# A change to a kernel

A Trainium2 kernel in raw Bass. Each change is traced through the code before it is run; then its result is given, and at the end why.

## The inputs

The reference program's inputs, by name, type and shape:

~~~text
x: float32 [4, 512, 512]
ctx_1024: float32 [4, 512, 256]
g_xattn: float32 [2]
g_ffn: float32 [2]
L0_xattn_in_proj_w: float32 [512, 256]
L0_xattn_conv_w: float32 [512, 1, 4]
L0_xattn_conv_b: float32 [512]
L0_xattn_x_proj_w: float32 [48, 512]
L0_xattn_dt_proj_w: float32 [512, 16]
L0_xattn_dt_proj_b: float32 [512]
L0_xattn_A_log: float32 [512, 16]
L0_xattn_D: float32 [512]
L0_ffn_w1: float32 [2048, 512]
L0_ffn_w2: float32 [512, 2048]
L1_xattn_Wq: float32 [128, 256]
L1_xattn_bq: float32 [128]
L1_xattn_Wk: float32 [128, 256]
L1_xattn_bk: float32 [128]
L1_ffn_proj1: float32 [2048, 512]
L1_ffn_proj1_bias: float32 [2048]
L1_ffn_proj2: float32 [512, 2048]
L1_ffn_proj2_bias: float32 [512]
L1_ffn_gate_w: float32 [512, 8]
~~~

## The kernel

This version passes the check below. Parts that the changes do not touch are left out, as marked.

~~~python
from contextlib import ExitStack
import numpy as np
import concourse.bass as bass
from concourse import mybir
F32 = mybir.dt.float32
BF16 = mybir.dt.bfloat16
ALU = mybir.AluOpType
ACT = mybir.ActivationFunctionType
AX = mybir.AxisListType
P = 128
B = 4
L = 512
D = 512
C = 256
FF = 2048
NS = 16
R = 16
TAPS = 4
T = L // P
J = D // P
KC = C // P
FT = FF // P
FC = FF // 512
HALF = 2
W = HALF * L
HN = NS * (J // HALF)
SCANBUFS = 3
DECAYBUFS = 3
RING = 4
PAD = TAPS - 1
LN_EPS = 1e-5
Q_EPS = 1e-5
MAGIC = 1.5 * 2.0 ** 23
SLOTS = 15
PC_CONVW, PC_CONVB, PC_DTB, PC_D, PC_ALOG = 0, TAPS, TAPS + 1, TAPS + 2, TAPS + 3
PC_N = TAPS + 3 + NS
SCAN_SLOTS = {4: (0, None), 5: (1, 2), 6: (3, 4), 7: (5, 6), 8: (7, 8), 9: (9, 10), 10: (11, 12), 11: (13, 14), 12: (15, None)}
QK_SLOT = 5
ATT_SLOTS = {6: 0, 7: 1, 8: 2, 9: 3}
ATT_LAST_SLOT = 10
ZSTAT_SLOT = 10
ZS_SLOT = 12
GATE_SLOT = 13
QUANT_SLOT = 14
WEIGHT_SLOTS = (({3: (0, 1), 4: (2,), 5: (3,)}, {6: (0, 1), 7: (2, 3)}),
                ({9: (0, 1), 10: (2, 3)}, {11: (0, 1), 12: (2, 3)}))
SUM_BANKS = (4, 5)
DT_BANKS = (0, 1, 5, 6)
FFN_UP = {5: (None, 0), **{6 + i: (2 * i + 1, 2 * i + 2) for i in range(FT // 2 - 1)}, 13: (FT - 1, None)}
FFN_DOWN = {6: (0, None), **{7 + i: (2 * i + 1, 2 * i + 2) for i in range(FT // 2 - 1)}, 14: (None, FT - 1)}
def state_at(slot, which):
    return SCAN_SLOTS[slot][which] if slot in SCAN_SLOTS else None
class Tally:
    def __init__(self, sem, per):
        self.sem, self.per, self.n = sem, per, 0
    def start(self):
        assert self.n in (0, self.per), (self.n, self.per)
        self.n = 0
    def link(self, eng, b, ins):
        self.n += 1
        ins.then_inc(self.sem, 1)
        eng.wait_ge(self.sem, b * self.per + self.n)
def program(nc, x_d, ctxT_d, ipw_d, xpw_d, dtw_d, pch_d, w1_d, w2_d, wqk_d, bqk_d, ffn_d, b1_d, b2_d, gate_d,
            ident_d, identb_d, pick_d, out_d):
    with ExitStack() as ctx:
        def sb(name, shape, dt=F32):
            return ctx.enter_context(nc.sbuf_tensor(name, shape, dt))
        def sem(name):
            return ctx.enter_context(nc.semaphore(name))
        banks = [ctx.enter_context(nc.psum_tensor(f"bank{i}", [P, 512], F32)) for i in range(8)]
        ident = sb("ident", [P, P])
# ... lines 72 to 74 left out
        expo = sb("expo", [P, 3])
# ... lines 76 to 88 left out
        wstat = sb("wstat", [P, 2, 4])
# ... lines 90 to 97 left out
        work = sb("work", [P, SCANBUFS, HALF, L])
# ... lines 99 to 111 left out
        stage = sb("stage", [P, 4 * FF])
        h = [stage[:, i * FF:(i + 1) * FF] for i in range(2)]
        xb = stage[:, 2 * FF:3 * FF].rearrange("p (t d) -> p t d", t=T)
        xnT = stage[:, 3 * FF:4 * FF].rearrange("p (k l) -> p k l", k=J)
        hq = sb("hq", [P, FF], BF16)
        hqT = sb("hqT", [P, FT, P], BF16)
        xn = sb("xn", [P, 2, D])
        hT = sb("hT", [P, 4, L])
        sptmp = (work[:, 2, :, :], hT[:, 0:HALF, :])
        zs = (xn, qk)
        fst = sb("fst", [P, T, 24])
        bf_bank = [banks[i][:, :].bitcast(BF16) for i in range(8)]
        s_first = sem("s_first")
        s_const = sem("s_const")
        s_stage = sem("s_stage")
        s_ctx = sem("s_ctx")
        s_x = sem("s_x")
        s_ring = [sem(f"s_ring{i}") for i in range(RING)]
        s_out = sem("s_out")
        s_stored = sem("s_stored")
        s_ones = sem("s_ones")
        s_aneg = sem("s_aneg")
        s_gates = sem("s_gates")
        s_b2 = sem("s_b2")
        s_wsq = sem("s_wsq")
        s_wmean = sem("s_wmean")
        s_wms = sem("s_wms")
        s_wstat = sem("s_wstat")
        s_wscaled = sem("s_wscaled")
        s_wclip = sem("s_wclip")
        s_wq = sem("s_wq")
# ... lines 143 to 166 left out
        s_hc = sem("s_hc")
        s_acc = sem("s_acc")
        s_sum = sem("s_sum")
# ... lines 170 to 213 left out
        pool_s = Tally(sem("pool_s"), 0)
# ... lines 215 to 230 left out
        carried = {e: sem(f"s_carried_{e}") for e in ("dve", "pool")}
        def carry_wait(eng, name):
            eng.sem_inc(carried[name], 1)
        block = ctx.enter_context(nc.Block())
        @block.sync
        def _(sp):
            def load_ring(slot, f):
                sp.dma_start(ring[:, slot, :], ffn_d[f]).then_inc(s_ring[slot], 16)
            sp.dma_start(ctxT[:], ctxT_d[0].rearrange("(k p) l -> p k l", p=P)).then_inc(s_ctx, 16)
            for dst, src in first_consts:
                sp.dma_start(dst, src).then_inc(s_first, 16)
            for dst, src in consts:
                sp.dma_start(dst, src).then_inc(s_const, 16)
            sp.dma_start(xres[:], x_d[0].rearrange("(t p) d -> p t d", p=P)).then_inc(s_x, 16)
            sp.dma_start(stage[:].rearrange("p (k f) -> p k f", k=J),
                         w1_d.rearrange("(k p) f -> p k f", p=P)).then_inc(s_stage, 16)
            for f in range(RING):
                load_ring(f, f)
            sp.wait_ge(s_wq, 4)
            sp.dma_start(stage[:].rearrange("p (k f) -> p k f", k=FT),
                         w2_d.rearrange("(k p) f -> p k f", p=P)).then_inc(s_stage, 16)
            def load_context(b):
                sp.wait_ge(s_qkmm, (b - 1) * 2 + 2)
                sp.dma_start(ctxT[:], ctxT_d[b].rearrange("(k p) l -> p k l", p=P)).then_inc(s_ctx, 16)
            def run(b, more, context_after):
                if more:
                    sp.wait_ge(s_x2, b * T + T)
                    sp.dma_start(xres[:], x_d[b + 1].rearrange("(t p) d -> p t d", p=P)).then_inc(s_x, 16)
                for f in range(FT):
                    if more or f + RING < FT:
                        sp.wait_ge(s_fmm2, b * FT + f + 1)
                        load_ring(f % RING, (f + RING) % FT)
                    if f == FT // 2 and context_after:
                        load_context(b + 2)
                for t in range(T):
                    sp.wait_ge(s_x4, b * T + t + 2)
                    sp.dma_start(out_d[b, t * P:(t + 1) * P, :], xb[:, t, :]).then_inc(s_out, 16)
                sp.wait_ge(s_out, (b + 1) * T * 16)
                sp.sem_inc(s_stored, 1)
            sp.sem_inc(s_stored, 1)
# ... lines 271 to 274 left out
            run(B - 1, False, False)
            sp.wait_ge(s_out, B * T * 16)
        @block.tensor
        def _(pe):
            def scan_bcast(b, n, i):
                if n == 0 and i == 0:
                    pe.wait_ge(s_split, b + 1)
                    pe.wait_ge(s_spmax, b * J + J)
                else:
                    pe.wait_ge(s_bcc, b * 2 * NS + 2 * n + i)
                pe.matmul(banks[0][:], pick[:, i * NS + n:i * NS + n + 1].broadcast_to([P, P]), xd3[:],
                          start=True, stop=True).then_inc(s_bc, 1)
            def bcast_next(b, slot, which, i):
                n = state_at(slot, which)
                if n is not None and n + 1 < NS:
                    scan_bcast(b, n + 1, i)
            def sum_half(slot, which):
                n = state_at(slot, which)
                if n is not None:
                    pe.wait_ge(s_hc, 2 * n + 2)
                    for q in range(HALF):
                        last = pe.matmul(banks[SUM_BANKS[q]][:], ident[:], work[:, (2 * n + 1) % SCANBUFS, q, :],
                                         start=n == 0, stop=n == NS - 1)
                    last.then_inc(s_sum, 1)
            def att_transpose(b, j):
                pe.wait_ge(s_eprob, b * J + j + 1)
                for k in range(J):
                    last = pe.transpose(banks[1][:, k * P:(k + 1) * P], ex[:, k * P:(k + 1) * P], ident[:])
                last.then_inc(s_eT, 1)
            def project(b, prev, j):
                if j == 0:
                    pe.wait_ge(s_ctx, b * 16 + 16)
                    if prev is not None:
                        pe.wait_ge(s_x1, prev * T + T)
                elif j == 1 and prev is not None:
                    pe.wait_ge(s_qT, prev * T + T)
# ... lines 311 to 316 left out
            def low_rank(b):
                pe.wait_ge(s_u, b + 1)
                for j in range(J):
                    last = pe.matmul(banks[0][:], xpw[:, j, :], u[:, j, :], start=j == 0, stop=j == J - 1)
                last.then_inc(s_xdbl, 1)
            def step_sizes(b, prev):
                pe.wait_ge(s_xd, b + 1)
                if prev is not None:
                    pe.wait_ge(s_gelu, prev * T * FC + T * FC)
                for j in range(J):
                    pe.matmul(banks[DT_BANKS[j]][:], dtw[:, j * P:(j + 1) * P], xd[0:R, :],
                              start=True, stop=True).then_inc(s_dtmm, 1)
            def qk_products(b, prev, i):
                if i:
                    pe.wait_ge(s_qk, b * 2 + 1)
                for k in range(KC):
                    last = pe.matmul(banks[1][:], wqk[:, k, i, :], ctxT[:, k, :], start=k == 0, stop=k == KC - 1)
                last.then_inc(s_qkmm, 1)
            def energies(b, j):
                if j:
                    pe.wait_ge(s_att, b * J + j)
                else:
                    pe.wait_ge(s_qk, b * 2 + 2)
                pe.matmul(banks[1][:], qk[:, 0, j * P:(j + 1) * P], qk[:, 1, :],
                          start=True, stop=True).then_inc(s_emm, 1)
            def gate_transposes(b, ts):
                for t in ts:
                    if t == 0:
                        pe.wait_ge(s_y, b * 2 + 2)
                        pe.wait_ge(s_att, b * J + J)
                    if t >= 2:
                        pe.wait_ge(s_x1, b * T + t - 1)
                    for j in range(J):
                        last = pe.transpose(banks[(t + 1) % 2][:, j * P:(j + 1) * P], u[:, j, t * P:(t + 1) * P], ident[:])
                    last.then_inc(s_yT, 1)
            def q_transposes(b, ts):
                for t in ts:
                    pe.wait_ge(s_q1, b * T + t + 1)
                    if t:
                        pe.wait_ge(s_qT, b * T + t)
                    else:
                        pe.wait_ge(s_x1, b * T + T - 1)
                    for k in range(J):
                        last = pe.transpose(bf_bank[1][:, k * P:(k + 1) * P], q1[:, t % 2, k * P:(k + 1) * P], identb[:])
                    last.then_inc(s_q1T, 1)
# ... lines 362 to 373 left out
            def down1(b, t):
                pe.wait_ge(s_ev0, b * T + t + 1)
                pe.wait_ge(s_ev1, b * T + t + 1)
                if t:
                    pe.wait_ge(s_x2, b * T + t)
                for f in range(FT):
                    last = pe.matmul(banks[7][:], hqT[:, f, :], w2q[:, f, :], start=f == 0, stop=f == FT - 1)
                last.then_inc(s_mm2, 1)
# ... lines 382 to 396 left out
            def norm_transpose(b, i):
                bank = 3 if i < T else 2 + i % 2
                pe.wait_ge(s_xn, b * 2 * T + i + 1)
                if i < T:
                    pe.wait_ge(s_ev1, b * T + min(i + 2, T))
                if i == T - 1:
                    pe.wait_ge(s_xnTc, b * 2 * T + T - 1)
                if i == T:
                    pe.wait_ge(s_ev0, b * T + T)
                if i > T:
                    pe.wait_ge(s_xnTc, b * 2 * T + i - 1)
                for k in range(J):
                    last = pe.transpose(banks[bank][:, k * P:(k + 1) * P], xn[:, i % 2, k * P:(k + 1) * P], ident[:])
                last.then_inc(s_xnT, 1)
# ... lines 411 to 421 left out
            def f_up(b, f):
                if f is None:
                    return
                if f >= 2:
                    pe.wait_ge(s_fgelu, b * FT + f - 1)
                else:
                    pe.wait_ge(s_xnTc, b * 2 * T + 2 * T)
                pe.wait_ge(s_ring[f % RING], (b * (FT // RING) + f // RING + 1) * 16)
                for k in range(J):
                    last = pe.matmul(banks[2 + f % 2][:], ring[:, f % RING, k * P:(k + 1) * P], xnT[:, k, :],
                                     start=k == 0, stop=k == J - 1)
                last.then_inc(s_fmm1, 1)
            def f_down(b, f):
                if f is None:
                    return
                pe.wait_ge(s_fgelu, b * FT + f + 1)
                if f == 0:
                    pe.wait_ge(s_x3, b * T + T)
                for t in range(T):
                    last = pe.matmul(banks[4 + t][:], hT[:, f % 4, t * P:(t + 1) * P], ring[:, f % RING, D:2 * D],
                                     start=f == 0, stop=f == FT - 1)
                last.then_inc(s_fmm2, 1)
# ... lines 444 to 474 left out
            def pass_(b, scans, rest=True):
                m, prev = (b + 1, b) if rest else (0, None)
                for slot in range(SLOTS):
# ... lines 478 to 516 left out
                        bcast_next(m, slot, 0, 1)
                        if slot in ATT_SLOTS:
                            energies(m, ATT_SLOTS[slot])
                        if slot == QK_SLOT:
                            qk_products(m, prev, 1)
                    if rest:
                        if slot == 4:
                            norm_transpose(b, 5)
                        if slot == 5:
                            norm_transpose(b, 7)
                        f_up(b, ups[1])
                    else:
                        sum_half(slot, 0)
                    if scans:
                        bcast_next(m, slot, 1, 0)
                        if slot == GATE_SLOT:
                            gate_transposes(m, (2, 3))
                    if rest:
                        f_down(b, downs[0])
                    if scans:
                        bcast_next(m, slot, 1, 1)
                        if slot == QUANT_SLOT:
                            q_transposes(m, (0, 1))
                    if rest:
                        f_down(b, downs[1])
                    else:
                        sum_half(slot, 1)
                    if scans and slot == QUANT_SLOT:
                        q_transposes(m, (2, 3))
            def weights(slot):
                if slot == 5:
                    weight_mean(0)
                if slot == 10:
                    weight_mean(1)
            def weight_mean(i):
                pe.wait_ge(s_wsq, 4 * i + 4)
                for c in range(4):
                    last = pe.matmul(banks[3][:, i:i + 1], ones[:], wsum[:, i, c:c + 1], start=c == 0, stop=c == 3)
                last.then_inc(s_wmean, 1)
            pe.wait_ge(s_first, first_wait)
            pass_(None, True, rest=False)
            pe.wait_ge(s_wq, 8)
            with pe.Fori(0, B - 1) as i:
                pass_(i, True)
            pass_(B - 1, False)
        @block.scalar
        def _(act):
            def copy_bc(b, n, i):
                dst = (bcast, ccast)[i]
                act.wait_ge(s_bc, b * 2 * NS + 2 * n + i + 1)
                if n >= 2:
                    if i:
                        act.wait_ge(s_hc, b * HN + 2 * (n - 1))
                    else:
                        act.wait_ge(s_dbu, b * NS + n - 1)
                        act.wait_ge(s_dbuP, b * NS + n - 1)
                act.activation(dst[:, n % 2, :], banks[0][:], ACT.Copy).then_inc(s_bcc, 1)
            def copy_next(b, slot, which, i):
                n = state_at(slot, which)
                if n is not None and n + 1 < NS:
                    copy_bc(b, n + 1, i)
            def decay_half(b, s):
                if s >= DECAYBUFS:
                    act.wait_ge(s_scan, b * HN + s - DECAYBUFS + 1)
                n, p = divmod(s, 2)
                if n == 0:
                    act.wait_ge(s_dt, b * 2 + p + 1)
                for q in range(HALF):
                    last = act.activation(decay[:, s % DECAYBUFS, q, 1:], dt[:, p * HALF + q, 1:], ACT.Exp,
                                          scale=a_neg[:, p * HALF + q, n:n + 1])
                last.then_inc(s_decay, 1)
            def decays(b, slot, which):
                n = state_at(slot, which)
                if n is not None:
                    if n == 0:
                        decay_half(b, 0)
                    for s in (2 * n + 1, 2 * n + 2):
                        if s < HN:
                            decay_half(b, s)
            def project_copy(b, prev, j):
                act.wait_ge(s_inproj, b * J + j + 1)
                if j >= 2:
                    act.wait_ge(s_conv, b * J + j - 1)
                elif prev is not None and j == 0:
                    act.wait_ge(s_y, prev * 2 + 2)
                    act.wait_ge(s_yT, prev * T + T)
                act.activation(xpad[:, j % 2, PAD:], banks[j % 2][:], ACT.Copy)
                act.activation(u[:, j, :], banks[j % 2][:], ACT.Identity, scale=pch[:, j, TAPS - 1:TAPS],
                               bias=pch[:, j, PC_CONVB:PC_CONVB + 1]).then_inc(s_inprojc, 1)
            def silu_u(b):
                act.wait_ge(s_conv, b * J + J)
                act.activation(u[:], u[:], ACT.Silu).then_inc(s_u, 1)
            def low_rank_copy(b, prev):
                act.wait_ge(s_xdbl, b + 1)
                if prev is not None:
                    act.wait_ge(s_bc, prev * 2 * NS + 2 * NS)
                act.activation(xd[:], banks[0][:], ACT.Copy)
                act.activation(xd3[:], banks[0][:], ACT.Copy).then_inc(s_xd, 1)
# ... lines 615 to 629 left out
            def first_copy(b, prev, i):
                if i:
                    act.wait_ge(s_split, b + 1)
                elif prev is not None:
                    act.wait_ge(s_dbu, prev * NS + NS)
                    act.wait_ge(s_dbuP, prev * NS + NS)
                copy_bc(b, 0, i)
# ... lines 637 to 658 left out
            def att_copy(b, prev, j):
                act.wait_ge(s_eT, b * J + j + 1)
                if prev is not None:
                    act.wait_ge(s_xm, prev * T + T)
                act.activation(attT[:, :, j * P:(j + 1) * P], banks[1][:].rearrange("p (k m) -> p k m", k=J),
                               ACT.Copy).then_inc(s_att, 1)
            def qk_copy(b, prev, i):
                act.wait_ge(s_qkmm, b * 2 + i + 1)
                act.activation(qk[:, i, :], banks[1][:], ACT.Identity, bias=bqk[:, i:i + 1]).then_inc(s_qk, 1)
            def energy_exp(b, j):
                act.wait_ge(s_emax, b * J + j + 1)
                if j:
                    act.wait_ge(s_eT, b * J + j)
                act.activation(ex[:], banks[1][:], ACT.Exp, bias=ast[:, j, 0:1],
                               accum_out=ast[:, j, 1:2]).then_inc(s_eexp, 1)
            def gates_silu(b):
                act.wait_ge(s_emm, b * J + J)
                for j in range(J):
                    act.wait_ge(s_zrs, b * J + j + 1)
                    act.activation(zs[j // HALF][:, j % HALF, :], xres[:, j, :], ACT.Silu, scale=zst[:, j, 9:10],
                                   bias=zst[:, j, 10:11]).then_inc(s_zs, 1)
            def q_copy(b, ts):
                for t in ts:
                    act.wait_ge(s_q1T, b * T + t + 1)
                    act.activation(qT[:, :, t * P:(t + 1) * P],
                                   bf_bank[1][:, 0:J * P].rearrange("p (k l) -> p k l", k=J),
                                   ACT.Copy).then_inc(s_qT, 1)
            def gelu1(b, t):
                for c in range(FC):
                    g = t * FC + c
                    act.wait_ge(s_mm1, b * T * FC + g + 1)
                    if c == 0 and t >= 2:
                        act.wait_ge(s_hq, b * T + t - 1)
                    act.activation(h[t % 2][:, c * 512:(c + 1) * 512], banks[4 + g % 3][:], ACT.Gelu,
                                   scale=mst[:, t, 13:14]).then_inc(s_gelu, 1)
            def norm_copy(b, i):
                act.wait_ge(s_xnT, b * 2 * T + i + 1)
                t = i % T
                if i >= T:
                    act.wait_ge(s_xm, b * T + t + 1)
                bank = 3 if i < T else 2 + i % 2
                act.activation(xnT[:, :, t * P:(t + 1) * P], banks[bank][:].rearrange("p (k l) -> p k l", k=J),
                               ACT.Copy).then_inc(s_xnTc, 1)
            def h_copy(b, t):
                act.wait_ge(s_hqT, b * 2 * T + 2 * t + 1)
                if t:
                    act.wait_ge(s_mm2, b * T + t)
                act.activation(hqT[:, 0:FT // 2, :], bf_bank[2].rearrange("p (f l) -> p f l", l=P),
                               ACT.Copy).then_inc(s_ev0, 1)
                act.wait_ge(s_hqT, b * 2 * T + 2 * t + 2)
                act.activation(hqT[:, FT // 2:, :], bf_bank[3].rearrange("p (f l) -> p f l", l=P),
                               ACT.Copy).then_inc(s_ev1, 1)
            def f_gelu(b, f):
                act.wait_ge(s_fmm1, b * FT + f + 1)
                if f >= 4:
                    act.wait_ge(s_fmm2, b * FT + f - 3)
                act.activation(hT[:, f % 4, :], banks[2 + f % 2][:], ACT.Gelu, bias=b1[:, f:f + 1]).then_inc(s_fgelu, 1)
            def pass_(b, scans, rest=True):
                m, prev = (b + 1, b) if rest else (0, None)
# ... lines 718 to 765 left out
                            norm_copy(b, 7)
                        for f in FFN_UP.get(slot, ()):
                            if f is not None:
                                f_gelu(b, f)
                    if scans:
                        copy_next(m, slot, 1, 0)
                        decays(m, slot, 1)
                        if slot == ZS_SLOT:
                            gates_silu(m)
                        copy_next(m, slot, 1, 1)
                        if slot == QUANT_SLOT:
                            q_copy(m, range(T))
            def weights(slot):
                for i, (squares, rounds) in enumerate(WEIGHT_SLOTS):
                    if slot in squares:
                        square(i, squares[slot])
                    if slot in rounds:
                        for c in rounds[slot]:
                            scale(i, c)
                        for c in rounds[slot]:
                            quantise(i, c)
            def set_up():
                act.wait_ge(s_const, const_wait)
                act.activation(gates[:], gates[:], ACT.Tanh).then_inc(s_gates, 1)
                act.activation(a_neg[:], pch[:, :, PC_ALOG:], ACT.Exp).then_inc(s_aneg, 1)
                act.wait_ge(s_aneg, 1)
                act.activation(a_neg[:], a_neg[:], ACT.Copy, scale=-1.0).then_inc(s_aneg, 1)
                act.wait_ge(s_aneg, 2)
                act.wait_ge(s_gates, 1)
            def square(i, cs):
                junk = (w1q if i == 0 else w2q)[:].rearrange("p a b -> p (a b)")
                act.wait_ge(s_stage, 16 * (i + 1))
                for c in cs:
                    act.activation(junk[:, c * FF:(c + 1) * FF], stage[:, c * FF:(c + 1) * FF], ACT.Square,
                                   accum_out=wsum[:, i, c:c + 1]).then_inc(s_wsq, 1)
            def scale(i, c):
                w = stage[:, c * FF:(c + 1) * FF]
                act.wait_ge(s_wstat, i + 1)
                act.activation(w, w, ACT.Identity, scale=wstat[:, i, 1:2], bias=expo[:, 2:3]).then_inc(s_wscaled, 1)
            def quantise(i, c):
                dst = (w1q if i == 0 else w2q)[:].rearrange("p a b -> p (a b)")
                act.wait_ge(s_wclip, 4 * i + c + 1)
                act.activation(dst[:, c * FF:(c + 1) * FF], stage[:, c * FF:(c + 1) * FF], ACT.Copy,
                               bias=-MAGIC).then_inc(s_wq, 1)
            act.wait_ge(s_first, first_wait)
            pass_(None, True, rest=False)
            with act.Fori(0, B - 1) as i:
                pass_(i, True)
            pass_(B - 1, False)
        @block.vector
        def _(dve):
            def half_step(b, prev, n, p):
                s = 2 * n + p
                js = slice(p * HALF, (p + 1) * HALF)
                w3 = work[:, s % SCANBUFS, :, :]
                flat = w3.rearrange("p a l -> p (a l)")
                if p == 0:
                    dve.wait_ge(s_bcc, b * 2 * NS + 2 * n + 1)
                    if s >= SCANBUFS and prev is None:
                        dve.wait_ge(s_sum, (s - SCANBUFS + 1) // 2)
                    elif s >= SCANBUFS:
                        dve.wait_ge(s_acc, b * HN + s - SCANBUFS + 1)
                    dve.tensor_tensor(w3, du[:, js, :], bcast[:, n % 2, :].unsqueeze(1).broadcast_to([P, HALF, L]),
                                      ALU.mult).then_inc(s_dbu, 1)
                    dve.wait_ge(s_dbu, b * NS + n + 1)
                else:
                    dve.wait_ge(s_dbuP, b * NS + n + 1)
                dve.wait_ge(s_decay, b * HN + s + 1)
                dve.tensor_tensor_scan(flat, decay[:, s % DECAYBUFS, :, :].rearrange("p a l -> p (a l)"), flat, 0.0,
                                       ALU.mult, ALU.add).then_inc(s_scan, 1)
                dve.wait_ge(s_scan, b * HN + s + 1)
                dve.wait_ge(s_bcc, b * 2 * NS + 2 * n + 2)
                dve.tensor_tensor(w3, w3, ccast[:, n % 2, :].unsqueeze(1).broadcast_to([P, HALF, L]),
                                  ALU.mult).then_inc(s_hc, 1)
            def convolve(b, j):
                if j == 0:
# ... lines 842 to 850 left out
            def split(b):
                dve.wait_ge(s_xd, b + 1)
                tmp = x1n
                dve_p.link(dve, b, dve.tensor_tensor(tmp, xd[:], xd3[:], ALU.subtract))
                dve_p.link(dve, b, dve.tensor_copy(xd3[64:128, :], tmp[64:128, :]))
                dve_p.link(dve, b, dve.tensor_tensor(tmp[96:128, :], tmp[96:128, :], xd3[96:128, :], ALU.subtract))
                dve.tensor_copy(xd3[96:128, :], tmp[96:128, :]).then_inc(s_split, 1)
            def softplus_max(b):
                for j in range(J):
                    dve.wait_ge(s_spabs, b * J + j + 1)
                    dve.tensor_scalar(dt[:, j, :], banks[DT_BANKS[j]][:], pch[:, j, PC_DTB:PC_DTB + 1], 0.0,
                                      ALU.add, ALU.max).then_inc(s_spmax, 1)
            def softplus_tmp(b):
                for p in range(2):
                    dve.wait_ge(s_spexp, b * 2 + p + 1)
                    dve.tensor_scalar(sptmp[p], work[:, p, :, :], 1.0, -1.0, ALU.add, ALU.add).then_inc(s_sptmp, 1)
            def softplus_sum(b, p):
                js = slice(p * HALF, (p + 1) * HALF)
                dve.wait_ge(s_log, b * 2 + p + 1)
                dve.wait_ge(s_spln, b * 2 + p + 1)
                dve_p.link(dve, b, dve.tensor_tensor(sptmp[p], sptmp[p], du[:, js, :], ALU.add))
                dve.tensor_tensor(dt[:, js, :], dt[:, js, :], sptmp[p], ALU.add).then_inc(s_dt, 1)
                dve.wait_ge(s_dt, b * 2 + p + 1)
                dve.tensor_tensor(du[:, js, :], dt[:, js, :], u[:, js, :], ALU.mult).then_inc(s_du, 1)
# ... lines 875 to 904 left out
            def half(b, prev, slot, which, p):
                if state_at(slot, which) is not None:
                    half_step(b, prev, state_at(slot, which), p)
            def energy_max(b, slot):
                if slot in ATT_SLOTS:
                    j = ATT_SLOTS[slot]
                    dve.wait_ge(s_emm, b * J + j + 1)
                    dve.tensor_reduce(ast[:, j, 0:1], banks[1][:], AX.X, ALU.max, negate=True).then_inc(s_emax, 1)
# ... lines 913 to 938 left out
            def first_sum(b, t):
                dve.wait_ge(s_yT, b * T + t + 1)
                dve.scalar_tensor_tensor(xres[:, t, :], banks[(t + 1) % 2][:], gates[:, 0:1], xres[:, t, :],
                                         ALU.mult, ALU.add).then_inc(s_x1, 1)
                dve.wait_ge(s_x1, b * T + t + 1)
                dve_m.link(dve, b, dve.bn_stats(mst[:, t, 0:6], xres[:, t, :]))
                carry_wait(dve, "dve")
                dve.bn_aggr(mst[:, t, 6:8], mst[:, t, 0:6]).then_inc(s_x1st, 1)
            def quantise(b, t):
                st = mst[:, t, :]
                dve.wait_ge(s_x1rs, b * T + t + 1)
                if t:
                    dve.wait_ge(s_q1, b * T + t)
                dve_m.link(dve, b, dve.tensor_scalar(x1n, xres[:, t, :], st[:, 6:7], st[:, 9:10],
                                                     ALU.subtract, ALU.mult))
                dve_m.link(dve, b, dve.tensor_reduce(st[:, 10:11], x1n, AX.X, ALU.max, apply_absolute_value=True))
                dve_m.link(dve, b, dve.tensor_scalar(st[:, 11:12], st[:, 10:11], Q_EPS, 1.0 / 127.0,
                                                     ALU.max, ALU.mult))
                dve_m.link(dve, b, dve.reciprocal(st[:, 12:13], st[:, 11:12]))
                dve.tensor_scalar(st[:, 13:14], st[:, 11:12], wstat[:, 0, 2:3], None, ALU.mult)
                dve_m.link(dve, b, dve.tensor_scalar(x1n, x1n, st[:, 12:13], MAGIC, ALU.mult, ALU.add))
                if t >= 2:
                    dve.wait_ge(s_q1T, b * T + t - 1)
                dve.tensor_scalar(q1[:, t % 2, :], x1n, MAGIC, 127.0, ALU.subtract, ALU.min).then_inc(s_q1, 1)
            def att_probs(b, slot):
                j = ATT_SLOTS[slot]
                dve.wait_ge(s_eexp, b * J + j + 1)
                dve_m.link(dve, b, dve.reciprocal(ast[:, j, 2:3], ast[:, j, 1:2]))
                dve.tensor_scalar(ex[:], ex[:], ast[:, j, 2:3], None, ALU.mult).then_inc(s_eprob, 1)
            def norm(b, i):
                t = i % T
                st = fst[:, t, 8:18]
                dve_f.link(dve, b, dve.bn_stats(st[:, 0:6], xb[:, t, :]))
                carry_wait(dve, "dve")
                dve.bn_aggr(st[:, 6:8], st[:, 0:6]).then_inc(s_lnst, 1)
            def norm_apply(b, i):
                t = i % T
                st = fst[:, t, 8:18]
                dve.wait_ge(s_lnrs, b * 2 * T + i + 1)
                if i >= 2:
                    dve.wait_ge(s_xnT, b * 2 * T + i - 1)
                dve.tensor_scalar(xn[:, i % 2, :], xb[:, t, :], st[:, 6:7], st[:, 9:10],
                                  ALU.subtract, ALU.mult).then_inc(s_xn, 1)
            def h_scale(b, t):
                st = fst[:, t, :]
                dve.wait_ge(s_gelu, b * T * FC + (t + 1) * FC)
                dve_f.link(dve, b, dve.tensor_reduce(st[:, 0:1], h[t % 2], AX.X, ALU.max, apply_absolute_value=True))
                dve_f.link(dve, b, dve.tensor_scalar(st[:, 1:2], st[:, 0:1], Q_EPS, 1.0 / 127.0, ALU.max, ALU.mult))
                dve.reciprocal(st[:, 2:3], st[:, 1:2]).then_inc(s_hsc, 1)
            def h_quant(b, t):
                dve.wait_ge(s_hr, b * T + t + 1)
                if t:
                    dve.wait_ge(s_hqT, b * 2 * T + 2 * t)
                dve.tensor_scalar(hq[:], h[t % 2], MAGIC, 127.0, ALU.subtract, ALU.min).then_inc(s_hq, 1)
            def second(b, t):
                st = fst[:, t, :]
                dve_f.link(dve, b, dve.tensor_scalar(st[:, 4:5], st[:, 1:2], wstat[:, 1, 3:4], None, ALU.mult))
                dve.wait_ge(s_mm2, b * T + t + 1)
                if t == 0:
                    dve.wait_ge(s_stored, b + 1)
                dve.scalar_tensor_tensor(xb[:, t, :], banks[7][:], st[:, 4:5], xres[:, t, :],
                                         ALU.mult, ALU.add).then_inc(s_x2, 1)
                dve.wait_ge(s_x2, b * T + t + 1)
                norm(b, t)
            def third(b, t):
                dve.wait_ge(s_xm, b * T + t + 1)
                dve.scalar_tensor_tensor(xb[:, t, :], banks[4 + t][:], gates[:, 1:2], xb[:, t, :],
                                         ALU.mult, ALU.add).then_inc(s_x3, 1)
                dve.wait_ge(s_x3, b * T + t + 1)
                norm(b, T + t)
            def fourth(b):
                dve.wait_ge(s_fmm2, b * FT + FT)
                dve.wait_ge(s_x3b, b * T + T)
                for t in range(T):
                    dve.scalar_tensor_tensor(xb[:, t, :], banks[4 + t][:], gates[:, 3:4], xb[:, t, :],
                                             ALU.mult, ALU.add).then_inc(s_x4, 1)
            dve.memset(ones[:], 1.0).then_inc(s_ones, 1)
            dve.memset(xpad[:, :, 0:PAD], 0.0).then_inc(s_pad, 1)
            dve.sem_inc(s_x4, 1)
            dve.memset(decay[:, :, :, 0:1], 0.0).then_inc(s_pad, 1)
            dve.wait_ge(s_pad, 2)
            dve.wait_ge(s_first, first_wait)
            def gate_bias():
                dve.wait_ge(s_const, const_wait)
                dve.wait_ge(s_gates, 1)
                dve.tensor_scalar(b2[:], b2[:], gates[:, 3:4], None, ALU.mult).then_inc(s_b2, 1)
            def weight_clip(i, c):
                w = stage[:, c * FF:(c + 1) * FF]
                dve.wait_ge(s_wscaled, 4 * i + c + 1)
                dve.tensor_scalar(w, w, MAGIC - 1.0, MAGIC + 1.0, ALU.max, ALU.min).then_inc(s_wclip, 1)
            def weight_mean(i):
                dve.wait_ge(s_wmean, i + 1)
                dve.tensor_scalar(wstat[:, i, 0:1], banks[3][:, i:i + 1], 1.0 / (FF * D), Q_EPS,
                                  ALU.mult, ALU.max).then_inc(s_wms, 1)
            def weights(slot):
                if slot == 5:
                    weight_mean(0)
                if slot == 10:
                    weight_mean(1)
                for i, (squares, rounds) in enumerate(WEIGHT_SLOTS):
                    for c in rounds.get(slot, ()):
                        weight_clip(i, c)
            def pass_(b, scans, rest=True):
                m, prev = (b + 1, b) if rest else (0, None)
                if rest:
                    dve_f.start()
                if scans:
                    dve_m.start()
                for slot in range(SLOTS):
                    if slot == 3:
                        middle(b, m, scans, rest)
                    if rest:
                        if slot < 2:
                            h_scale(b, slot)
                        if slot == 4:
                            third(b, 1)
                            norm_apply(b, 4)
                        if slot == 5:
                            norm_apply(b, 6)
                    if scans:
                        if slot == 0:
                            convolve(m, 0)
                        if slot == 1:
                            convolve(m, 2)
                        half(m, prev, slot, 0, 0)
                    if rest:
                        if slot < 2:
                            h_quant(b, slot)
                        if slot == 1:
                            second(b, 0)
                        if slot == 4:
                            third(b, 2)
                            third(b, 3)
                    else:
                        weights(slot)
                    if scans:
                        if slot == 0:
                            convolve(m, 1)
                        if slot == 1:
                            convolve(m, 3)
                        half(m, prev, slot, 0, 1)
                        energy_max(m, slot)
                    if rest:
                        if slot == 4:
                            norm_apply(b, 5)
                        if slot == 5:
                            norm_apply(b, 7)
                    if scans:
                        half(m, prev, slot, 1, 0)
                        half(m, prev, slot, 1, 1)
                        mixer_last(m, prev, slot)
                    if rest and slot == SLOTS - 1:
                        fourth(b)
# ... lines 1092 to 1096 left out
        def _(pool):
            def softplus_log(b):
                for p in range(2):
                    pool.wait_ge(s_sptmp, b * 2 + p + 1)
                    pool.tensor_tensor(sptmp[p], work[:, p, :, :], sptmp[p], ALU.subtract).then_inc(s_log, 1)
            def start_sum(b, prev):
                for j in range(J):
                    if j % HALF == 0:
                        pool.wait_ge(s_du, b * 2 + j // HALF + 1)
                    carry_wait(pool, "pool")
                    pool.tensor_scalar(u[:, j, :], u[:, j, :], pch[:, j, PC_D:PC_D + 1], 1.0,
                                       ALU.mult, ALU.mult).then_inc(s_accin, 1)
                pool.wait_ge(s_accin, b * J + J)
                state_input(b, prev, 0)
# ... lines 1111 to 1123 left out
            def rsqrt(tally, b, tmp, var, eps, out, last=None):
                carry_wait(pool, "pool")
                tally.link(pool, b, pool.tensor_scalar(tmp, var, eps, 1.0, ALU.add, ALU.mult))
                ins = pool.tensor_tensor(out, tmp, expo[:, 0:1], ALU.pow)
                if last is None:
                    tally.link(pool, b, ins)
                else:
                    ins.then_inc(last, 1)
            def state_input(b, prev, n):
                s = 2 * n + 1
                pool.wait_ge(s_bcc, b * 2 * NS + 2 * n + 1)
                if s >= SCANBUFS:
                    pool.wait_ge(s_acc, n if prev is None else b * HN + s - SCANBUFS + 1)
                pool.tensor_tensor(work[:, s % SCANBUFS, :, :], du[:, HALF:, :],
                                   bcast[:, n % 2, :].unsqueeze(1).broadcast_to([P, HALF, L]), ALU.mult)\
                    .then_inc(s_dbuP, 1)
            def accumulate(b, prev, n, p):
                s = 2 * n + p
                js = slice(p * HALF, (p + 1) * HALF)
                if prev is None and p:
                    if n == NS - 1:
                        pool.wait_ge(s_sum, NS)
                        pool.sem_inc(s_acc, NS)
                    return
                pool.wait_ge(s_hc, b * HN + s + 1)
                if n:
                    pool.wait_ge(s_acc, n if prev is None else b * HN + s - 1)
                pool.tensor_tensor(u[:, js, :], u[:, js, :], work[:, s % SCANBUFS, :, :], ALU.add).then_inc(s_acc, 1)
            def half(b, prev, slot, which, p):
                n = state_at(slot, which)
                if n is not None:
                    accumulate(b, prev, n, p)
                    if p == 0 and n + 1 < NS:
                        state_input(b, prev, n + 1)
            def mixer_last(b, slot):
                if slot == ZSTAT_SLOT:
                    for j in range(J):
                        st = zst[:, j, :]
                        pool.wait_ge(s_zst, b * J + j + 1)
                        rsqrt(pool_m, b, st[:, 8:9], st[:, 7:8], LN_EPS, st[:, 9:10])
                        carry_wait(pool, "pool")
                        pool.tensor_scalar(st[:, 10:11], st[:, 6:7], st[:, 9:10], -1.0, ALU.mult,
                                           ALU.mult).then_inc(s_zrs, 1)
                if slot == GATE_SLOT:
                    for t in range(T):
# ... lines 1169 to 1171 left out
            def norm(b, i):
                st = fst[:, i % T, 8:18]
                pool.wait_ge(s_lnst, b * 2 * T + i + 1)
                rsqrt(pool_f, b, st[:, 8:9], st[:, 7:8], LN_EPS, st[:, 9:10], s_lnrs)
            def h_round(b, t):
                pool.wait_ge(s_hsc, b * T + t + 1)
                carry_wait(pool, "pool")
                pool.tensor_scalar(h[t % 2], h[t % 2], fst[:, t, 2:3], MAGIC, ALU.mult, ALU.add).then_inc(s_hr, 1)
            def bias(b, t):
                pool.wait_ge(s_xn, b * 2 * T + T + t + 1)
                if t == 0:
                    pool.wait_ge(s_b2, 1)
                pool.tensor_tensor(xb[:, t, :], xb[:, t, :], b2[:], ALU.add).then_inc(s_x3b, 1)
            pool.memset(expo[:, 0:1], -0.5).then_inc(pool_s.sem, 1)
            pool.memset(expo[:, 2:3], MAGIC)
            pool.memset(expo[:, 1:2], 0.5).then_inc(s_ones, 1)
            pool.wait_ge(pool_s.sem, 1)
            pool.wait_ge(s_ones, 2)
            pool_s.n = 1
            pool.wait_ge(s_const, const_wait)
            def weight_rms(i):
                st = wstat[:, i, :]
                pool.wait_ge(s_wms, i + 1)
                pool_s.link(pool, 0, pool.tensor_tensor(st[:, 1:2], st[:, 0:1], expo[:, 0:1], ALU.pow))
                pool_s.link(pool, 0, pool.tensor_tensor(st[:, 2:3], st[:, 0:1], expo[:, 1:2], ALU.pow))
                if i == 0:
                    pool.sem_inc(s_wstat, 1)
                else:
                    pool.wait_ge(s_gates, 1)
                    carry_wait(pool, "pool")
                    pool.tensor_scalar(st[:, 3:4], st[:, 2:3], 1.0, gates[:, 2:3], ALU.mult, ALU.mult)\
                        .then_inc(s_wstat, 1)
            def weights(slot):
                if slot == 5:
                    weight_rms(0)
                if slot == 10:
                    weight_rms(1)
            def pass_(b, scans, rest=True):
                m, prev = (b + 1, b) if rest else (0, None)
                if rest:
                    pool_f.start()
                if scans:
                    pool_m.start()
                for slot in range(SLOTS):
                    if slot == 3:
                        middle(b, m, prev, scans, rest)
                    if rest:
                        if slot < 2:
                            h_round(b, slot)
                        if slot == 4:
                            norm(b, 5)
                        if slot == 5:
                            bias(b, 2)
                    else:
                        weights(slot)
                    if scans:
                        half(m, prev, slot, 0, 0)
                    if rest:
                        if slot == 1:
                            norm(b, 0)
                        if slot == 4:
                            norm(b, 6)
                            norm(b, 7)
                            bias(b, 0)
                        if slot == 5:
                            bias(b, 3)
                    if scans:
                        half(m, prev, slot, 0, 1)
                    if rest:
                        if slot == 4:
                            bias(b, 1)
                    if scans:
                        half(m, prev, slot, 1, 0)
                        half(m, prev, slot, 1, 1)
                        mixer_last(m, slot)
# ... lines 1247 to 1250 left out
def kernel(x, ctx_1024, g_xattn, g_ffn, L0_xattn_in_proj_w, L0_xattn_conv_w, L0_xattn_conv_b, L0_xattn_x_proj_w,
# ... lines 1252 to 1259 left out
    rank, rest = xp[:R].T, xp[R:].T
# ... lines 1261 to 1289 left out
    args = [nc.dram_tensor(name, a.shape, mybir.dt.from_np(a.dtype), kind="ExternalInput").ap()
            for name, a in arrays.items()]
    out = nc.dram_tensor("out_dram", (B, L, D), F32, kind="ExternalOutput").ap()
# ... lines 1293 to 1296 left out
~~~

## The check

Each version is built for the chip and then run in the instruction-level simulator with its race detector on. The run must end, and the outputs must be finite and agree with the reference within bounds. A version can fail by a data race, a semaphore race, a deadlock, NaN or inf, wrong values, a read of memory that it has not written, or a refusal by the build. The simulator fills memory that was never written with NaN and refuses most reads of bytes that still belong to an earlier tile. The race detector takes semaphore waits and drains, with what follows from them, as order. Queue order serves between TensorE's matmuls and transposes, except in the row-tile case below; on another engine it does not order a compute instruction's write after an earlier compute instruction's read, whatever the distance. It also counts as data races, when nothing orders them, two engines on one PSUM bank and 32-partition quadrant, reads included; two matmuls from different row tiles of one tiling mode into one bank and quadrant; and two Pool instructions in which different Q7 cores both read or both write the same 16 partitions, the cores being counted from each operand's start partition. A wait on an engine's compute instruction covers its earlier compute instructions. Most reads of SBUF or PSUM bytes last written under another tensor's name are refused, padding included.

## Change 1, to the kernel above

~~~diff
--- before.py
+++ after.py
@@ -42,8 +42,10 @@
 ZS_SLOT = 12
 GATE_SLOT = 13
 QUANT_SLOT = 14
-WEIGHT_SLOTS = (({3: (0, 1), 4: (2,), 5: (3,)}, {6: (0, 1), 7: (2, 3)}),
-                ({9: (0, 1), 10: (2, 3)}, {11: (0, 1), 12: (2, 3)}))
+W_SQUARE = {3: (0, (0, 1)), 4: (0, (2, 3)), 9: (1, (0, 1)), 10: (1, (2, 3))}
+W_MEAN = {5: 0, 11: 1}
+W_SCALE = {6: (0, (0, 1)), 7: (0, (2, 3)), 11: (1, (0, 1)), 12: (1, (2, 3))}
+W_ROUND = {slot + 1: what for slot, what in W_SCALE.items()}
 SUM_BANKS = (4, 5)
 DT_BANKS = (0, 1, 5, 6)
 FFN_UP = {5: (None, 0), **{6 + i: (2 * i + 1, 2 * i + 2) for i in range(FT // 2 - 1)}, 13: (FT - 1, None)}
@@ -246,9 +248,10 @@
                          w1_d.rearrange("(k p) f -> p k f", p=P)).then_inc(s_stage, 16)
             for f in range(RING):
                 load_ring(f, f)
-            sp.wait_ge(s_wq, 4)
-            sp.dma_start(stage[:].rearrange("p (k f) -> p k f", k=FT),
-                         w2_d.rearrange("(k p) f -> p k f", p=P)).then_inc(s_stage, 16)
+            for c in range(4):
+                sp.wait_ge(s_wq, c + 1)
+                sp.dma_start(stage[:, c * FF:(c + 1) * FF].rearrange("p (k f) -> p k f", k=FT // 4),
+                             w2_d[c * (FF // 4):(c + 1) * (FF // 4)].rearrange("(k p) f -> p k f", p=P)).then_inc(s_stage, 16)
             def load_context(b):
                 sp.wait_ge(s_qkmm, (b - 1) * 2 + 2)
                 sp.dma_start(ctxT[:], ctxT_d[b].rearrange("(k p) l -> p k l", p=P)).then_inc(s_ctx, 16)
@@ -288,14 +291,18 @@
                 n = state_at(slot, which)
                 if n is not None and n + 1 < NS:
                     scan_bcast(b, n + 1, i)
-            def sum_half(slot, which):
+            def sum_half(n):
+                pe.wait_ge(s_hc, 2 * n + 2)
+                for q in range(HALF):
+                    last = pe.matmul(banks[SUM_BANKS[q]][:], ident[:], work[:, (2 * n + 1) % SCANBUFS, q, :],
+                                     start=n == 0, stop=n == NS - 1)
+                last.then_inc(s_sum, 1)
+            def sum_halves(slot, which):
                 n = state_at(slot, which)
-                if n is not None:
-                    pe.wait_ge(s_hc, 2 * n + 2)
-                    for q in range(HALF):
-                        last = pe.matmul(banks[SUM_BANKS[q]][:], ident[:], work[:, (2 * n + 1) % SCANBUFS, q, :],
-                                         start=n == 0, stop=n == NS - 1)
-                    last.then_inc(s_sum, 1)
+                if n:
+                    sum_half(n - 1)
+                if n == NS - 1:
+                    sum_half(n)
             def att_transpose(b, j):
                 pe.wait_ge(s_eprob, b * J + j + 1)
                 for k in range(J):
@@ -526,7 +533,7 @@
                             norm_transpose(b, 7)
                         f_up(b, ups[1])
                     else:
-                        sum_half(slot, 0)
+                        sum_halves(slot, 0)
                     if scans:
                         bcast_next(m, slot, 1, 0)
                         if slot == GATE_SLOT:
@@ -540,14 +547,12 @@
                     if rest:
                         f_down(b, downs[1])
                     else:
-                        sum_half(slot, 1)
+                        sum_halves(slot, 1)
                     if scans and slot == QUANT_SLOT:
                         q_transposes(m, (2, 3))
             def weights(slot):
-                if slot == 5:
-                    weight_mean(0)
-                if slot == 10:
-                    weight_mean(1)
+                if slot in W_MEAN:
+                    weight_mean(W_MEAN[slot])
             def weight_mean(i):
                 pe.wait_ge(s_wsq, 4 * i + 4)
                 for c in range(4):
@@ -775,15 +780,18 @@
                         copy_next(m, slot, 1, 1)
                         if slot == QUANT_SLOT:
                             q_copy(m, range(T))
+                    if not rest:
+                        weights_last(slot)
             def weights(slot):
-                for i, (squares, rounds) in enumerate(WEIGHT_SLOTS):
-                    if slot in squares:
-                        square(i, squares[slot])
-                    if slot in rounds:
-                        for c in rounds[slot]:
-                            scale(i, c)
-                        for c in rounds[slot]:
-                            quantise(i, c)
+                if slot in W_SQUARE:
+                    square(*W_SQUARE[slot])
+                if slot in W_MEAN:
+                    mean(W_MEAN[slot])
+            def weights_last(slot):
+                if slot in W_ROUND:
+                    quantise(*W_ROUND[slot])
+                if slot in W_SCALE:
+                    scale(*W_SCALE[slot])
             def set_up():
                 act.wait_ge(s_const, const_wait)
                 act.activation(gates[:], gates[:], ACT.Tanh).then_inc(s_gates, 1)
@@ -794,19 +802,25 @@
                 act.wait_ge(s_gates, 1)
             def square(i, cs):
                 junk = (w1q if i == 0 else w2q)[:].rearrange("p a b -> p (a b)")
-                act.wait_ge(s_stage, 16 * (i + 1))
                 for c in cs:
+                    act.wait_ge(s_stage, 16 * (i * (c + 1) + 1))
                     act.activation(junk[:, c * FF:(c + 1) * FF], stage[:, c * FF:(c + 1) * FF], ACT.Square,
                                    accum_out=wsum[:, i, c:c + 1]).then_inc(s_wsq, 1)
-            def scale(i, c):
-                w = stage[:, c * FF:(c + 1) * FF]
+            def mean(i):
+                act.wait_ge(s_wmean, i + 1)
+                act.activation(wstat[:, i, 0:1], banks[3][:, i:i + 1], ACT.Copy, scale=1.0 / (FF * D)).then_inc(s_wms, 1)
+            def scale(i, cs):
                 act.wait_ge(s_wstat, i + 1)
-                act.activation(w, w, ACT.Identity, scale=wstat[:, i, 1:2], bias=expo[:, 2:3]).then_inc(s_wscaled, 1)
-            def quantise(i, c):
+                for c in cs:
+                    w = stage[:, c * FF:(c + 1) * FF]
+                    act.activation(w, w, ACT.Identity, scale=wstat[:, i, 1:2],
+                                   bias=expo[:, 2:3]).then_inc(s_wscaled, 1)
+            def quantise(i, cs):
                 dst = (w1q if i == 0 else w2q)[:].rearrange("p a b -> p (a b)")
-                act.wait_ge(s_wclip, 4 * i + c + 1)
-                act.activation(dst[:, c * FF:(c + 1) * FF], stage[:, c * FF:(c + 1) * FF], ACT.Copy,
-                               bias=-MAGIC).then_inc(s_wq, 1)
+                for c in cs:
+                    act.wait_ge(s_wclip, 4 * i + c + 1)
+                    act.activation(dst[:, c * FF:(c + 1) * FF], stage[:, c * FF:(c + 1) * FF], ACT.Copy,
+                                   bias=-MAGIC).then_inc(s_wq, 1)
             act.wait_ge(s_first, first_wait)
             pass_(None, True, rest=False)
             with act.Fori(0, B - 1) as i:
@@ -1026,17 +1040,10 @@
                 w = stage[:, c * FF:(c + 1) * FF]
                 dve.wait_ge(s_wscaled, 4 * i + c + 1)
                 dve.tensor_scalar(w, w, MAGIC - 1.0, MAGIC + 1.0, ALU.max, ALU.min).then_inc(s_wclip, 1)
-            def weight_mean(i):
-                dve.wait_ge(s_wmean, i + 1)
-                dve.tensor_scalar(wstat[:, i, 0:1], banks[3][:, i:i + 1], 1.0 / (FF * D), Q_EPS,
-                                  ALU.mult, ALU.max).then_inc(s_wms, 1)
             def weights(slot):
-                if slot == 5:
-                    weight_mean(0)
-                if slot == 10:
-                    weight_mean(1)
-                for i, (squares, rounds) in enumerate(WEIGHT_SLOTS):
-                    for c in rounds.get(slot, ()):
+                if slot in W_ROUND:
+                    i, cs = W_ROUND[slot]
+                    for c in cs:
                         weight_clip(i, c)
             def pass_(b, scans, rest=True):
                 m, prev = (b + 1, b) if rest else (0, None)
@@ -1192,6 +1199,8 @@
             def weight_rms(i):
                 st = wstat[:, i, :]
                 pool.wait_ge(s_wms, i + 1)
+                carry_wait(pool, "pool")
+                pool_s.link(pool, 0, pool.tensor_scalar(st[:, 0:1], st[:, 0:1], Q_EPS, 1.0, ALU.max, ALU.mult))
                 pool_s.link(pool, 0, pool.tensor_tensor(st[:, 1:2], st[:, 0:1], expo[:, 0:1], ALU.pow))
                 pool_s.link(pool, 0, pool.tensor_tensor(st[:, 2:3], st[:, 0:1], expo[:, 1:2], ALU.pow))
                 if i == 0:
@@ -1202,10 +1211,8 @@
                     pool.tensor_scalar(st[:, 3:4], st[:, 2:3], 1.0, gates[:, 2:3], ALU.mult, ALU.mult)\
                         .then_inc(s_wstat, 1)
             def weights(slot):
-                if slot == 5:
-                    weight_rms(0)
-                if slot == 10:
-                    weight_rms(1)
+                if slot in W_MEAN:
+                    weight_rms(W_MEAN[slot])
             def pass_(b, scans, rest=True):
                 m, prev = (b + 1, b) if rest else (0, None)
                 if rest:
~~~

### Trace

1. The hunks in the diff's order.
 - Constants: `WEIGHT_SLOTS` becomes `W_SQUARE`, `W_MEAN`, `W_SCALE` and `W_ROUND` (slots 7, 8, 12, 13).
 - SP: the single w2 load becomes four loads into `stage[:, c*FF:(c+1)*FF]`, each behind `s_wq >= c+1`, all incrementing `s_stage`.
 - PE: `sum_half(n)` is now issued one state later through `sum_halves`; banks 4 and 5, `s_hc`, `s_sum`. `weight_mean` follows `W_MEAN` (5 and 11), bank 3.
 - ACT: `weights` and a new `weights_last`; `square` waits per chunk on `s_stage`; a new `mean` reads bank 3 and writes `wstat[:, i, 0:1]`; `scale` and `quantise` take chunk tuples.
 - DVE: `weight_mean` is removed; `weight_clip` goes by `W_ROUND`.
 - Pool: `weight_rms` gains a max with `Q_EPS` and follows `W_MEAN`.

2. Layout of the split load. The old view was `w2_d.rearrange("(k p) f -> p k f", p=P)` with 16 blocks of 512 columns. Chunk c now takes rows 512c to 512c+511, four blocks, into columns 2048c to 2048c+2047. Old block k = 4c+k' sat at column 512k = 2048c+512k'. The addresses are identical, and 128 × 4 × 512 matches on both sides.

3. Can chunk c of w2 land on w1 data still in use? `sp.wait_ge(s_wq, c + 1)` needs c+1 completed `quantise` activations. Those run in the order 0,1 (slot 7), 2,3 (slot 8), and each is the last reader of its chunk, behind `s_wclip`. The overwrite is ordered.

4. PE lag of sums. Position n=0: `if n:` is false. Position 1 issues sum 0, position 8 issues sum 7 with `s_hc >= 16`, position 15 (slot 12, which 0) issues sum 14, then 15. `None` skips both tests. All 16 increments occur, so Pool's `wait_ge(s_sum, NS)` can be met.
 - Does DVE stall? State n, p=0, waits `s_sum >= (2n-2)//2 = n-1`, which needs sum n-2, issued at position n-1. For n=15 it needs 14 increments, and sum 13 is issued at position 14.
 - The broadcasts at position n need copies whose waits are `s_dbu >= n` and `s_hc >= 2n` at most, for states up to n-1, which need sums only to n-3. No cycle shows.
 - Is the lagged buffer overwritten? Sum n-1 reads `work[(2n-1)%3]`. The next tenant is s = 2n+2, DVE state n+1, which waits `s_sum >= n`. For n=1: buffer 1, next s=4, wait 1. Pool's odd tenants follow even ones and use `s_acc >= n`. This closes.

5. The new mean on ACT. `act.wait_ge(s_wmean, i + 1)` follows PE's last matmul. ACT may read bank 3 and write a 4-byte SBUF word. Bank 3 is next written by PE's `weight_mean(1)`, behind `s_wsq >= 8`. Those squares follow mean 0 on ACT, and a wait on an engine's compute instruction covers its earlier compute instructions. Printed first-pass work uses banks 0, 1, 4, 5 and 6 besides. Whether ACT's `weights` stands before a copy that PE needs before its own `weights` lies in the omitted pass_ lines, so that is left undecided.

6. Pool's clamp. `pool_s.link(pool, 0, pool.tensor_scalar(st[:, 0:1], st[:, 0:1], Q_EPS, 1.0, ALU.max, ALU.mult))` follows `s_wms`, and its `link` waits before each power. `pool_s.n` starts at 1, so the waits run 2, 3, 4 and then 5, 6, 7, all by one engine in sequence. Value is max(mean, eps), as before. All are SBUF operands.

7. Weight chain order. Slot 6 scales 0,1. Slot 7: DVE clips 0,1, then ACT quantises 0,1 and scales 2,3. Slot 8 finishes. For w2: squares in 9 and 10, mean, rms and scale in 11, clip and quantise in 12, the last in 13. `s_wscaled` and `s_wclip` each run 1 to 8 in order, and `s_wq` reaches 8. DVE no longer writes `wstat`, but its reads of columns 2 and 3 come after a clip that follows `s_wscaled`, and hence `s_wstat`.

8. `s_stage`. Increments: w1 gives 16; w2 chunks 0 to 3 give 16 each, total 80. The waits are `16 * (i * (c + 1) + 1)`: for i=0 always 16, for i=1 they are 32, 48, 64, 80.
 - For i=0 only w1 can have been issued, since chunk 0 needs `s_wq >= 1`. That wait is clean.
 - For i=1, c=0: is 32 proof of chunk 0? SP waits only on `s_wq` between issues, never on `s_stage`. `s_wq` reaches 4 in ACT's slot 8, and the wait for 32 comes in slot 9. Nothing there holds chunks 1, 2 and 3 back until chunk 0 lands.
 - All four can therefore be outstanding at that wait. Chunk 1's 16 alone would carry 16 to 32, as would a mix such as 10 from chunk 0 and 6 from chunk 1.

9. Does sharing the SP queue order these completions? The Trainium skill's DMA page states that DMAs of one issuing engine do not complete first-in first-out, and that two in-flight DMAs on one semaphore can satisfy an intermediate wait before the first has landed. The same holds for 48 and 64; only 80, the full total, is unambiguous. The old code had one w2 load, issued after `s_wq >= 4`, so 32 was a total. Elsewhere, `s_ring` has a semaphore per slot, and `s_out` is waited at the batch's total.

10. Consequence: `square(1, (0, 1))` may read `stage[:, 0:2048]` before chunk 0 has landed, a data race behind the same fault. The primary form is a wait that different increments can meet, present on every schedule because no edge joins the four loads.

11. Weighing. The sum lag, mean, clamp and load layout hold in the printed lines. The fault is the intermediate `s_stage` waits at 32, 48 and 64. A semaphore race is forecast first, with an SBUF data race on `stage` as its companion. The remaining doubts are whether the detector counts same-queue DMA increments as ordered, and the hidden positions in pass_.

Verdict before the run: it fails with a semaphore race (chance of passing: 13 in 100).

### Result

The version failed with a semaphore race.

~~~text
SemaphoreRace: Activation (I-2066) waits for semaphore $102 s_stage >= 32, which can be met by SP (I-73) (incremented it to 32) and also by SP (I-79) (incremented it to 80): on hardware the wait may pass after either.
~~~

## Trying a fix

Steps 8 and 9 found this. ACT's wait in `square(1, (0, 1))` for `s_stage` >= 32 (I-2066) accepts either chunk load: SP's I-73 reaches 32, SP's I-79 reaches 80. The waits for 48 and 64 share the slip. Each w2 chunk needs its own semaphore, as `s_ring` has.

~~~diff
--- before.py
+++ after.py
@@ -127,4 +127,5 @@
         s_const = sem("s_const")
         s_stage = sem("s_stage")
+        s_stage2 = [sem(f"s_stage2_{c}") for c in range(4)]
         s_ctx = sem("s_ctx")
         s_x = sem("s_x")
@@ -252,5 +253,5 @@
                 sp.wait_ge(s_wq, c + 1)
                 sp.dma_start(stage[:, c * FF:(c + 1) * FF].rearrange("p (k f) -> p k f", k=FT // 4),
-                             w2_d[c * (FF // 4):(c + 1) * (FF // 4)].rearrange("(k p) f -> p k f", p=P)).then_inc(s_stage, 16)
+                             w2_d[c * (FF // 4):(c + 1) * (FF // 4)].rearrange("(k p) f -> p k f", p=P)).then_inc(s_stage2[c], 16)
             def load_context(b):
                 sp.wait_ge(s_qkmm, (b - 1) * 2 + 2)
@@ -804,5 +805,5 @@
                 junk = (w1q if i == 0 else w2q)[:].rearrange("p a b -> p (a b)")
                 for c in cs:
-                    act.wait_ge(s_stage, 16 * (i * (c + 1) + 1))
+                    act.wait_ge(s_stage2[c] if i else s_stage, 16)
                     act.activation(junk[:, c * FF:(c + 1) * FF], stage[:, c * FF:(c + 1) * FF], ACT.Square,
                                    accum_out=wsum[:, i, c:c + 1]).then_inc(s_wsq, 1)
~~~

Each stage semaphore now receives one DMA's 16 increments, so every wait for 16 is a full total and proves its own chunk landed. The four loads stay free to overlap. Four semaphores are added. The later chain of mean, clamp, clip and quantise closes in the printed lines; a fault hidden behind the first, in the slot 11 order or the lagged sums, remains the main risk. Chance of passing: 86 in 100.

The patched version passed the check.

The pass confirms that a total of 16 per chunk on its own semaphore closes the race, and the lagged sums and slot 11 chain pass with it; the patched version was not run on a chip. The patch cures the fault, adds no wait between the loads and gives up no part of the change. The three hunks work only together. A wait for 80 before the first w2 square would also be for a full total, but it would hold chunk 0's square for all four loads.

## Why change 1 failed

The rule is in the Trainium skill's DMA page: completion is not first-in first-out per issuing engine, and DMAs in flight on one semaphore can fill an intermediate count. Before the change one w2 load was issued after `s_wq` >= 4, so ACT's wait was for the full total.

A chip would be harmed too: the Square activation could read `stage` before chunk 0 has landed, and the skill page reports stale reads of this kind on trn2.

The trace in hindsight. Steps 8 and 9 decided it, and they hold on a recount. The bank list in step 5 holds too: `norm_transpose`, `f_up` and `down1` are not in the first pass, while `att_transpose`, `project_copy` (which reads `banks[j % 2]`), `DT_BANKS = (0, 1, 5, 6)` and `SUM_BANKS = (4, 5)` give 0, 1, 4, 5 and 6. The result settles step 11's doubt: increments from one queue are not taken as ordered. The companion data race of step 10 is not in the message. Step 5 left ACT's place for `weights` in pass_ open, and the sum lag rested on printed calls; the patched version keeps both and passes.

To carry over. When one DMA is split into several that share a semaphore, check every wait for less than the total: each increment that it does not count must be ordered after the wait, or after the increments that it counts. A wait on another semaphore between the issues helps only where it brings that order; here `s_wq` orders the w2 loads after the wait for 16, but it reaches 4 before the wait for 32. Where the order is missing, wait for the total, wait for the earlier piece before issuing the next, or give each piece its own semaphore.
